# A change to a kernel

A Trainium2 kernel in raw Bass. Each change is traced through the code before it is run; then its result is given, and at the end why.

## The inputs

From the reference program:

~~~python
kernel_name = 'mk_seq_preln_d2_jaxref_r8_7f4aa4'
~~~

The reference program's inputs, by name, type and shape:

~~~text
L0_attn_inputs: float32 [2, 1024, 128]
L0_attn_W_qkv: float32 [128, 4096]
L0_attn_W_out: float32 [2048, 128]
L0_ffn_w_gate: int32 [384, 128]
L0_ffn_w_up: int32 [384, 128]
L0_ffn_w_down: int32 [128, 384]
L1_attn_Wq: float32 [128, 1024]
L1_attn_Wk: float32 [128, 1024]
L1_attn_Wv: float32 [128, 1024]
L1_attn_Wo: float32 [1024, 128]
L1_attn_bo: float32 [128]
L1_ffn_gate_w: float32 [8, 128]
L1_ffn_w1: float32 [8, 128, 128]
L1_ffn_b1: float32 [8, 128]
L1_ffn_w2: float32 [8, 128, 128]
L1_ffn_b2: float32 [8, 128]
~~~

## The kernel

This version passes the check below.

~~~python
import numpy as np
import concourse.bass as bass
from concourse import mybir
from contextlib import ExitStack
F32 = mybir.dt.float32
F32R = mybir.dt.float32r
I32 = mybir.dt.int32
ALU = mybir.AluOpType
ACT = mybir.ActivationFunctionType
AX = mybir.AxisListType
P = 128
C = 128
BATCH = 2
SEQ = 1024
TOK = BATCH * SEQ
NT = TOK // P
QT = SEQ // P
D = 64
KVH = 16
FH = 384
E = 8
LAG = 3
CAP = int(1.25 * TOK / E)
EPS = 1e-5
MASKED = -1e34
LANES = 4
def alibi_slopes(n):
    base = 2.0 ** (-2.0 ** (-(np.log2(n) - 3)))
    return (base ** np.arange(1, n + 1, dtype=np.float32)).astype(np.float32)
class Core:
    def __init__(self, nc, ctx):
        self.nc = nc
        def sb(name, shape, dt=F32):
            return ctx.enter_context(nc.sbuf_tensor(name, shape, dt))
        def ps(name, cols):
            return ctx.enter_context(nc.psum_tensor(name, [P, cols], F32))
        self.x = sb("x", [P, NT, C])
        self.ident = sb("ident", [P, P])
        self.ones_row = sb("ones_row", [1, P])
        self.scores = ps("scores", 2048)
        self.S = [self.scores[:, 0:1024], self.scores[:, 1024:2048]]
        self.TP = [ps("TP0", 512), ps("TP1", 512)]
        self.O = ps("O", 512)
        self.PJ = ps("PJ", 512)
        self.ring = [self.TP[0], self.TP[1], self.PJ]
def wait(eng, sem, value):
    if isinstance(value, int) and value <= 0:
        return
    eng.wait_ge(sem, value)
class Norm:
    def __init__(self, core, ctx, name, exact):
        nc = core.nc
        self.core, self.exact = core, exact
        def sb(n, shape, dt=F32):
            return ctx.enter_context(nc.sbuf_tensor(f"{name}_{n}", shape, dt))
        def sem(n):
            return ctx.enter_context(nc.semaphore(f"{name}_{n}"))
        self.xn = sb("xn", [P, NT, C])
        self.sum = sb("sum", [P, NT])
        self.neg_mean = sb("neg_mean", [P, NT])
        self.squares = sb("squares", [P, NT])
        self.var = sb("var", [P, NT])
        self.std = sb("std", [P, NT])
        self.rstd = sb("rstd", [P, NT])
        self.tmp = sb("tmp", [P, NT])
        if exact:
            self.xT = sb("xT", [P, TOK])
        self.summed = sem("summed")
        self.mean_ready = sem("mean_ready")
        self.squared = sem("squared")
        self.dve_done = sem("dve_done")
        self.var_ready = sem("var_ready")
        self.std_ready = sem("std_ready")
        self.xn_ready = sem("xn_ready")
        self.turned = sem("turned")
        self.rounded = sem("rounded")
        self.split = sem("split")
    STEPS = NT // LANES
    def vector(self, dve, hi=None, lo=None, loaded=None):
        nc, x = self.core.nc, self.core.x
        n = [0]
        def then(ins):
            n[0] += 1
            ins.then_inc(self.dve_done, 1)
            dve.wait_ge(self.dve_done, n[0])
        for g in range(self.STEPS + 1):
            if g < self.STEPS:
                s = slice(g * LANES, (g + 1) * LANES)
                if loaded is not None:
                    dve.wait_ge(loaded[g], 16)
                nc.vector.reduce_sum(self.sum[:, s], x[:, s, :], axis=AX.X).then_inc(self.summed, 1)
            if g >= 1:
                s = slice((g - 1) * LANES, g * LANES)
                dve.wait_ge(self.summed, g)
                nc.vector.tensor_scalar(self.neg_mean[:, s], self.sum[:, s], -1.0 / C, None, ALU.mult)\
                    .then_inc(self.mean_ready, 1)
        def var(half):
            s = slice(half * NT // 2, (half + 1) * NT // 2)
            dve.wait_ge(self.squared, (half + 1) * self.STEPS // 2)
            nc.vector.tensor_scalar(self.var[:, s], self.squares[:, s], 1.0 / C, EPS, ALU.mult, ALU.add)\
                .then_inc(self.var_ready, 1)
        def scale(half):
            s = slice(half * NT // 2, (half + 1) * NT // 2)
            dve.wait_ge(self.std_ready, half + 1)
            then(nc.vector.reciprocal(self.rstd[:, s], self.std[:, s]))
            then(nc.vector.tensor_tensor(self.tmp[:, s], self.rstd[:, s], self.rstd[:, s], ALU.mult))
            then(nc.vector.tensor_tensor(self.tmp[:, s], self.tmp[:, s], self.var[:, s], ALU.mult))
            then(nc.vector.tensor_scalar(self.tmp[:, s], self.tmp[:, s], -0.5, 1.5, ALU.mult, ALU.add))
            then(nc.vector.tensor_tensor(self.rstd[:, s], self.rstd[:, s], self.tmp[:, s], ALU.mult))
            if half == 0:
                var(1)
            for t in range(s.start, s.stop):
                tile = nc.vector.tensor_scalar(self.xn[:, t, :], x[:, t, :], self.neg_mean[:, t:t + 1],
                                               self.rstd[:, t:t + 1], ALU.add, ALU.mult)
                if t % LANES == LANES - 1:
                    tile.then_inc(self.xn_ready, 1)
        def rest(g):
            cols = slice(g * 512, (g + 1) * 512)
            dve.wait_ge(self.rounded, g + 1)
            nc.vector.tensor_tensor(lo[:, cols], self.core.TP[g % 2][:], hi[:, cols].bitcast(F32),
                                    ALU.subtract).then_inc(self.split, 1)
        var(0)
        for half in range(2):
            scale(half)
            if not self.exact:
                rest(2 * half)
                rest(2 * half + 1)
    def scalar(self, act):
        nc = self.core.nc
        def sqrt(half):
            s = slice(half * NT // 2, (half + 1) * NT // 2)
            act.wait_ge(self.var_ready, half + 1)
            nc.scalar.activation(self.std[:, s], self.var[:, s], ACT.Sqrt).then_inc(self.std_ready, 1)
        for g in range(self.STEPS):
            act.wait_ge(self.mean_ready, g + 1)
            for t in range(g * LANES, (g + 1) * LANES):
                tile = nc.scalar.activation(self.xn[:, t, :], self.core.x[:, t, :], ACT.Square,
                                            bias=self.neg_mean[:, t:t + 1], accum_out=self.squares[:, t:t + 1])
            tile.then_inc(self.squared, 1)
            if g == self.STEPS // 2:
                sqrt(0)
        sqrt(1)
    def round(self, act, hi=None):
        nc = self.core.nc
        for g in range(self.STEPS):
            act.wait_ge(self.turned, g + 1)
            out = self.xT if self.exact else hi
            nc.scalar.activation(out[:, g * 512:(g + 1) * 512], self.core.TP[g % 2][:], ACT.Copy)\
                .then_inc(self.rounded, 1)
    def tensor(self, pe, steps=range(NT // LANES)):
        nc = self.core.nc
        for g in steps:
            pe.wait_ge(self.xn_ready, g + 1)
            if g >= 2:
                pe.wait_ge(self.rounded if self.exact else self.split, g - 1)
            for n in range(LANES):
                last = nc.tensor.transpose(self.core.TP[g % 2][:, n * P:(n + 1) * P],
                                           self.xn[:, g * LANES + n, :], self.core.ident[:])
            last.then_inc(self.turned, 1)
class Attention:
    def __init__(self, core, ctx, name, nq, w_q, w_k, w_out, slopes):
        nc = core.nc
        self.core, self.nq, self.name = core, nq, name
        self.w_q, self.w_k, self.w_out, self.slopes = w_q, w_k, w_out, slopes
        self.alibi = slopes is not None
        self.pairs = nq * KVH // 2
        self.units = BATCH * self.pairs
        self.n = self.units * QT
        def sb(n, shape, dt=F32):
            return ctx.enter_context(nc.sbuf_tensor(f"{name}_{n}", shape, dt))
        def sem(n):
            return ctx.enter_context(nc.semaphore(f"{name}_{n}"))
        self.xh = sb("xh", [P, TOK], F32R)
        self.xl = sb("xl", [P, TOK], F32R)
        self.V = sb("V", [P, NT, KVH * D])
        self.rel = sb("rel", [P, SEQ])
        self.raw = [sb(f"raw{k}", [P, 2, P]) for k in range(2)]
        self.w_hi = [sb(f"w_hi{k}", [P, 2, P], F32R) for k in range(2)]
        self.w_lo = [sb(f"w_lo{k}", [P, 2, P], F32R) for k in range(2)]
        self.w_o = [sb(f"w_o{k}", [P, C]) for k in range(2)]
        self.raw_loaded = [sem(f"raw_loaded{k}") for k in range(2)]
        self.w_o_loaded = [sem(f"w_o_loaded{k}") for k in range(2)]
        self.scaled = sem("scaled")
        self.hi_ready = sem("hi_ready")
        self.w_ready = sem("w_ready")
        self.filled = sem("filled")
        self.act_moved = sem("act_moved")
        self.dve_moved = sem("dve_moved")
        self.scored = sem("scored")
        self.maxed = sem("maxed")
        self.exped = sem("exped")
        self.projects = sem("projected")
        self.split_hi = sem("split_hi")
        self.split_lo = sem("split_lo")
        self.valued = sem("valued")
        self.o_copied = sem("o_copied")
        self.recip_done = sem("recip_done")
        self.normed = sem("normed")
        self.count_ring()
    def loop_memory(self, ctx):
        nc, name = self.core.nc, self.name
        def sb(n, shape, dt=F32):
            return ctx.enter_context(nc.sbuf_tensor(f"{name}_{n}", shape, dt))
        self.Qh0, self.Ql0 = ([sb(f"{n}{k}", [P, 512], F32R) for k in range(2)] for n in ("Qh0", "Ql0"))
        self.Kh0, self.Kl0 = ([sb(f"{n}{k}", [P, 512], F32R) for k in range(2)] for n in ("Kh0", "Kl0"))
        self.Qh1, self.Ql1 = (sb(n, [P, 512], F32R) for n in ("Qh1", "Ql1"))
        self.Kh1, self.Kl1 = (sb(n, [P, 512], F32R) for n in ("Kh1", "Kl1"))
        self.prob = [[sb(f"prob{h}{i}", [P, SEQ]) for i in range(4)] for h in range(2)]
        self.neg_max = sb("neg_max", [P, 2, 4])
        self.row_sum = sb("row_sum", [P, 2, 4])
        self.recip = sb("recip", [P, 2, 4])
        self.PT = [sb(f"PT{g}", [P, 2, 4 * (g + 1), 512]) for g in range(2)]
        self.o_sb = [sb(f"o_sb{i}", [P, 512]) for i in range(2)]
    def projected(self, s):
        u, t = (s + 6) // QT, s % QT
        if t not in (0, 2) or not 0 <= u < self.units:
            return ()
        return ((u, 2), (u, 3)) if t == 0 else ((u, 0), (u, 1))
    def split_count(self, u, m):
        return 4 * u + m
    def split_of(self, u, m):
        if m == 0:
            return self.Kh0[u % 2], self.Kl0[u % 2]
        if m == 1:
            return self.Qh0[u % 2], self.Ql0[u % 2]
        return (self.Kh1, self.Kl1) if m == 2 else (self.Qh1, self.Ql1)
    def chunks(self, e):
        return range(1 if e % QT < 4 else 2) if 0 <= e < self.n else range(0)
    def values_due(self, s):
        e = s - LAG - 4
        q, part = e // 4, e % 4
        if not 0 <= q < self.n // 4 or (q % 2 == 0 and part % 2):
            return None, ()
        return q, (2 * part, 2 * part + 1) if q % 2 else (part, part + 1)
    def outed(self, s):
        for late in (7, 9):
            q = (s - LAG - late) // 4
            if 0 <= q < self.n // 4 and s == 4 * q + LAG + late and late == (9 if q % 2 else 7):
                return q
        return None
    def steps(self):
        return range(self.n + LAG + 7)
    def count_ring(self):
        self.fill, self.emptied = {}, []
        done = {"act": 0, "dve": 0}
        def add(key, engine, parts=1):
            self.fill[key] = len(self.emptied)
            done[engine] += parts
            self.emptied.append((engine, done[engine]))
        for s in self.steps():
            e = s - LAG
            for c in self.chunks(e):
                add(("turn", e, c, 0), "act")
                add(("turn", e, c, 1), "dve")
            if (q := self.outed(s)) is not None:
                add(("out", q), "dve")
    def bank(self, r):
        return self.core.ring[r % 3]
    def wait_emptied(self, eng, r):
        if r >= 0:
            engine, count = self.emptied[r]
            wait(eng, self.act_moved if engine == "act" else self.dve_moved, count)
    def last_turn(self, e, half):
        return self.fill["turn", e, self.chunks(e)[-1], half]
    def load(self, sp, p):
        raw, loaded = self.raw[p % 2], self.raw_loaded[p % 2]
        sp.dma_start(raw[:, 0, :], self.w_q[:, p * P:(p + 1) * P]).then_inc(loaded, 16)
        if self.nq == 2:
            for twice in range(2):
                sp.dma_start(raw[:, 1, twice * D:(twice + 1) * D], self.w_k[:, p * D:(p + 1) * D]).then_inc(loaded, 16)
        else:
            for half in range(2):
                sp.dma_start(raw[:, 1, half * D:(half + 1) * D],
                             self.w_k[:, (2 * p + half) * D:(2 * p + half + 1) * D]).then_inc(loaded, 16)
    def load_first(self, sp):
        self.load(sp, 0)
        self.load(sp, 1)
        self.load_out(sp, 0)
        self.load_out(sp, 1)
    def load_out(self, sp, p):
        sp.dma_start(self.w_o[p % 2][:], self.w_out[p * P:(p + 1) * P, :]).then_inc(self.w_o_loaded[p % 2], 16)
    def sync(self, sp):
        for p in range(2, self.pairs):
            sp.wait_ge(self.w_ready, p - 1)
            self.load(sp, p)
            sp.wait_ge(self.filled, self.fill["out", 2 * BATCH * (p - 2) + 3] + 1)
            self.load_out(sp, p)
    def pool_weights(self, pool, p):
        nc, k = self.core.nc, p % 2
        pool.wait_ge(self.raw_loaded[k], 48 * (p // 2 + 1))
        if self.alibi:
            for h in range(2):
                cols = self.raw[k][:, 0, h * D:(h + 1) * D]
                nc.gpsimd.tensor_scalar(cols, cols, 1.0 / float(self.slopes[2 * p + h]), 0.0, ALU.mult, ALU.add)\
                    .then_inc(self.scaled, 1)
            pool.wait_ge(self.scaled, 2 * p + 2)
        if p >= 2:
            pool.wait_ge(self.projects, self.split_count(2 * (p - 2) + 1, 3) + 1)
        nc.gpsimd.tensor_copy(self.w_hi[k][:], self.raw[k][:]).then_inc(self.hi_ready, 1)
        pool.wait_ge(self.hi_ready, p + 1)
        nc.gpsimd.tensor_tensor(self.w_lo[k][:], self.raw[k][:], self.w_hi[k][:].bitcast(F32), ALU.subtract)\
            .then_inc(self.w_ready, 1)
    def pool_first(self, pool):
        for p in range(2):
            self.pool_weights(pool, p)
    def gpsimd(self, pool):
        nc = self.core.nc
        def norm(e):
            nk = (e % QT + 1) * P
            wait(pool, self.recip_done, e + 1)
            for h in range(2):
                p = self.prob[h][e % 4][:, 0:nk]
                nc.gpsimd.tensor_scalar(p, p, self.recip[:, h, e % 4:e % 4 + 1], 0.0, ALU.mult, ALU.add)\
                    .then_inc(self.normed, 1)
        for e in range(self.n):
            p = (e + 14) // (BATCH * QT)
            if e % (BATCH * QT) == 2 and 2 <= p < self.pairs:
                self.pool_weights(pool, p)
            norm(e)
    def tensor(self, pe):
        nc, core, n = self.core.nc, self.core, self.n
        def project(u, m):
            p, b, k = u // BATCH, u % BATCH, (u // BATCH) % 2
            part, half = 1 - m % 2, m // 2
            tok = slice(b * SEQ + half * 512, b * SEQ + (half + 1) * 512)
            if m == 0:
                wait(pe, self.w_ready, p + 1)
            if half == 0:
                wait(pe, self.split_lo, self.split_count(u, m) - 2 + 1)
            elif u > 0:
                wait(pe, self.maxed, 2 * (QT * u - 1) + m % 2 + 1)
            else:
                wait(pe, self.split_lo, self.split_count(u, m) - 2 + 1)
            out = core.S[m % 2][:, 512:1024]
            nc.tensor.matmul(out, self.w_hi[k][:, part, :], self.xh[:, tok], start=True, stop=False)
            nc.tensor.matmul(out, self.w_lo[k][:, part, :], self.xh[:, tok], start=False, stop=False)
            nc.tensor.matmul(out, self.w_hi[k][:, part, :], self.xl[:, tok], start=False, stop=True)\
                .then_inc(self.projects, 1)
        def scores(s):
            u, t = s // QT, s % QT
            if t % 4 == 0:
                wait(pe, self.split_lo, self.split_count(u, 1 if t == 0 else 3) + 1)
            for c in self.chunks(s):
                if t == 4 and c == 1 and u + 1 < self.units:
                    wait(pe, self.split_lo, self.split_count(u + 1, 1) + 1)
                k0, k1 = c * 512, min((c + 1) * 512, (t + 1) * P)
                kh, kl = self.split_of(u, 2 * c)
                qh, ql = (q[:, t % 4 * P:(t % 4 + 1) * P] for q in self.split_of(u, 1 + 2 * (t // 4)))
                for i, (q, k) in enumerate(((qh, kh), (qh, kl), (ql, kh))):
                    for h in range(2):
                        if i == 0:
                            wait(pe, self.maxed, 2 * (s - 1) + h + 1)
                        rows = slice(h * D, (h + 1) * D)
                        mm = nc.tensor.matmul(core.S[h][:, k0:k1], q[rows, :], k[rows, 0:k1 - k0],
                                              start=(i == 0), stop=(i == 2))
            mm.then_inc(self.scored, 1)
        def turn(e, c):
            rs = [self.fill["turn", e, c, half] for half in range(2)]
            tiles = range(4 * c, min(4 * c + 4, e % QT + 1))
            for h in range(2):
                wait(pe, self.normed, 2 * e + h + 1)
                for k in tiles:
                    for half in range(2):
                        if h == 0 and k == tiles[0]:
                            self.wait_emptied(pe, rs[half] - 3)
                        rows, col = slice(half * D, (half + 1) * D), (h * len(tiles) + k - tiles[0]) * D
                        mm = nc.tensor.transpose(self.bank(rs[half])[:, col:col + D],
                                                 self.prob[h][e % 4][rows, k * P:(k + 1) * P], core.ident[rows, rows])
                        if h == 1 and k == tiles[-1]:
                            mm.then_inc(self.filled, 1)
        def values(q, k):
            u, g = q // 2, q % 2
            p, b = u // BATCH, u % BATCH
            if k == 0:
                for half in range(2):
                    self.wait_emptied(pe, self.last_turn(4 * q + 3, half))
                wait(pe, self.o_copied, q)
            lo = max(0, k - 4 * g) * P
            for h in range(2):
                j = p if self.nq == 2 else 2 * p + h
                mm = nc.tensor.matmul(core.O[h * D:(h + 1) * D, lo:512], self.V[:, b * QT + k, j * D:(j + 1) * D],
                                      self.PT[g][:, h, k, lo:512], start=(k == 0), stop=(k == 4 * g + 3))
            if k == 4 * g + 3:
                mm.then_inc(self.valued, 1)
        def out(q):
            p = q // 2 // BATCH
            wait(pe, self.o_copied, q + 1)
            if q % 4 == 0:
                wait(pe, self.w_o_loaded[p % 2], 16 * (p // 2 + 1))
            r = self.fill["out", q]
            self.wait_emptied(pe, r - 3)
            for k in range(4):
                mm = nc.tensor.matmul(self.bank(r)[:, k * C:(k + 1) * C], self.o_sb[q % 2][:, k * P:(k + 1) * P],
                                      self.w_o[p % 2][:], start=True, stop=True)
            mm.then_inc(self.filled, 1)
        for m in range(2):
            project(0, m)
        for s in self.steps():
            e = s - LAG
            turns = self.chunks(e)
            if 0 in turns:
                turn(e, 0)
            if s < n:
                scores(s)
            if 1 in turns:
                turn(e, 1)
            if (q := self.outed(s)) is not None:
                out(q)
            for pj in self.projected(s):
                project(*pj)
            q, tiles = self.values_due(s)
            for k in tiles:
                values(q, k)
    def scalar(self, act):
        nc, core, n = self.core.nc, self.core, self.n
        def project(u, m):
            wait(act, self.projects, self.split_count(u, m) + 1)
            nc.scalar.activation(self.split_of(u, m)[0][:], core.S[m % 2][:, 512:1024], ACT.Copy)\
                .then_inc(self.split_hi, 1)
        def exp(e, h):
            nk = (e % QT + 1) * P
            wait(act, self.maxed, 2 * e + h + 1)
            if e >= 4:
                wait(act, self.recip_done, e - 3)
            p = self.prob[h][e % 4]
            nc.scalar.activation(p[:, 0:nk], p[:, 0:nk], ACT.Exp, bias=self.neg_max[:, h, e % 4:e % 4 + 1], scale=-1.0,
                                 accum_out=self.row_sum[:, h, e % 4:e % 4 + 1]).then_inc(self.exped, 1)
        def move(e, c):
            t, r = e % QT, self.fill["turn", e, c, 0]
            nk, q0 = min(4, t + 1 - 4 * c), (t % 4) * P
            wait(act, self.filled, r + 1)
            if t % 4 == 0:
                wait(act, self.valued, e // 4 - 1)
            nc.scalar.activation(self.PT[t // 4][:, :, 4 * c:4 * c + nk, q0:q0 + D],
                                 self.bank(r)[:, 0:2 * nk * D].rearrange("p (h k q) -> p h k q", h=2, q=D), ACT.Copy)\
                .then_inc(self.act_moved, 1)
        for m in range(2):
            project(0, m)
        for s in self.steps():
            turns = self.chunks(s - LAG)
            if 0 in turns:
                move(s - LAG, 0)
            if 0 <= s - 1 < n:
                exp(s - 1, 1)
            for pj in self.projected(s - 1)[1:]:
                project(*pj)
            if 1 in turns:
                move(s - LAG, 1)
            if s < n:
                exp(s, 0)
            for pj in self.projected(s)[:1]:
                project(*pj)
            q, tiles = self.values_due(s)
            if q is not None and tiles[-1] == 4 * (q % 2) + 3:
                wait(act, self.valued, q + 1)
                if q >= 2:
                    wait(act, self.filled, self.fill["out", q - 2] + 1)
                nc.scalar.activation(self.o_sb[q % 2][:], core.O[:], ACT.Copy).then_inc(self.o_copied, 1)
    def vector(self, dve):
        nc, core, n = self.core.nc, self.core, self.n
        def project(u, m):
            hi, lo = self.split_of(u, m)
            wait(dve, self.split_hi, self.split_count(u, m) + 1)
            nc.vector.tensor_tensor(lo[:], core.S[m % 2][:, 512:1024], hi[:].bitcast(F32), ALU.subtract)\
                .then_inc(self.split_lo, 1)
        def most(s, h):
            t, p = s % QT, s // (BATCH * QT)
            nk = (t + 1) * P
            if h == 0:
                wait(dve, self.scored, s + 1)
            if s >= 4:
                wait(dve, self.filled, self.last_turn(s - 4, 1) + 1)
            if s >= 4:
                wait(dve, self.exped, 2 * (s - 4) + h + 1)
            slope = float(self.slopes[2 * p + h]) if self.alibi else 1.0
            nc.vector.tensor_tensor_reduce(
                out=self.prob[h][s % 4][:, 0:nk], in0=core.S[h][:, 0:nk], in1=self.rel[:, SEQ - nk:SEQ],
                scale=-slope / 8, scalar=3e38, op0=ALU.add, op1=ALU.min,
                accum_out=self.neg_max[:, h, s % 4:s % 4 + 1]).then_inc(self.maxed, 1)
        def move(e, c):
            t, r = e % QT, self.fill["turn", e, c, 1]
            nk, q0 = min(4, t + 1 - 4 * c), (t % 4) * P + D
            wait(dve, self.filled, r + 1)
            if t % 4 == 0:
                wait(dve, self.valued, e // 4 - 1)
            nc.vector.tensor_copy(self.PT[t // 4][:, :, 4 * c:4 * c + nk, q0:q0 + D],
                                  self.bank(r)[:, 0:2 * nk * D].rearrange("p (h k q) -> p h k q", h=2, q=D))\
                .then_inc(self.dve_moved, 1)
        def recip(e):
            wait(dve, self.exped, 2 * e + 2)
            if e >= 4:
                wait(dve, self.normed, 2 * (e - 4) + 2)
            i = e % 4
            nc.vector.reciprocal(self.recip[:, :, i:i + 1], self.row_sum[:, :, i:i + 1]).then_inc(self.recip_done, 1)
        def add(q):
            u, g = q // 2, q % 2
            r, i = self.fill["out", q], u % BATCH * QT + 4 * g
            wait(dve, self.filled, r + 1)
            if q >= 4:
                wait(dve, self.dve_moved, self.emptied[self.fill["out", q - 4]][1])
            x = core.x[:, i:i + 4, :]
            nc.vector.tensor_tensor(x, self.bank(r)[:].rearrange("p (n c) -> p n c", c=C), x, ALU.add)\
                .then_inc(self.dve_moved, 1)
        for m in range(2):
            project(0, m)
        for s in self.steps():
            for pj in self.projected(s - 1)[:1]:
                project(*pj)
            if 0 <= s - 2 < n:
                recip(s - 2)
            turns = self.chunks(s - LAG)
            if 0 in turns:
                move(s - LAG, 0)
            if s < n:
                most(s, 0)
                most(s, 1)
            if 1 in turns:
                move(s - LAG, 1)
            if (q := self.outed(s)) is not None:
                add(q)
            for pj in self.projected(s - 1)[1:]:
                project(*pj)
def attention_layer(core, name, nq, w_q, w_k, w_v, w_out, slopes, x_in=None, bo=None):
    nc = core.nc
    with ExitStack() as ctx:
        att = Attention(core, ctx, name, nq, w_q, w_k, w_out, slopes)
        with ExitStack() as c1:
            norm = Norm(core, c1, name + "_norm", exact=False)
            wv = c1.enter_context(nc.sbuf_tensor(f"{name}_wv", [P, KVH * D], F32))
            wvh = c1.enter_context(nc.sbuf_tensor(f"{name}_wvh", [P, KVH * D], F32R))
            wvl = c1.enter_context(nc.sbuf_tensor(f"{name}_wvl", [P, KVH * D], F32R))
            bo_row = c1.enter_context(nc.sbuf_tensor(f"{name}_bo", [1, C], F32))
            def sem(n):
                return c1.enter_context(nc.semaphore(f"{name}_{n}"))
            x_loaded = None if x_in is None else [sem(f"x_loaded{g}") for g in range(norm.STEPS)]
            wv_loaded, bo_loaded = sem("wv_loaded"), sem("bo_loaded")
            wv_hi, wv_lo, const_ready, const_step = sem("wv_hi"), sem("wv_lo"), sem("const_ready"), sem("const_step")
            v_done, v_act, v_dve = sem("v_done"), sem("v_act"), sem("v_dve")
            bo_wide = sem("bo_wide")
            block = c1.enter_context(nc.Block())
            @block.sync
            def _(sp):
                if x_in is not None:
                    for g in range(4):
                        sp.dma_start(core.x[:, 4 * g:4 * g + 4, :],
                                     x_in[4 * g * P:4 * (g + 1) * P, :].rearrange("(n p) c -> p n c", p=P))\
                            .then_inc(x_loaded[g], 16)
                sp.dma_start(wv[:], w_v).then_inc(wv_loaded, 16)
                att.load_first(sp)
                if bo is not None:
                    sp.dma_start(bo_row[:], bo.rearrange("(a c) -> a c", a=1)).then_inc(bo_loaded, 16)
            @block.gpsimd
            def _(pool):
                if x_in is not None:
                    nc.gpsimd.memset(core.ident[:], 0.0).then_inc(const_step, 1)
                    nc.gpsimd.memset(core.ones_row[:], 1.0).then_inc(const_step, 1)
                    pool.wait_ge(const_step, 2)
                    nc.gpsimd.affine_select(out=core.ident[:], in_=core.ident[:], compare_op=ALU.not_equal,
                                            fill=1.0, base=0, pattern=[[-1, P]], channel_multiplier=1)\
                        .then_inc(const_ready, 1)
                table = att.rel
                if att.alibi:
                    nc.gpsimd.iota(table[:], pattern=[[8, SEQ]], base=-8 * (SEQ - P), channel_multiplier=-8,
                                   allow_small_or_imprecise_dtypes=True).then_inc(const_step, 1)
                else:
                    nc.gpsimd.memset(table[:], 0.0).then_inc(const_step, 1)
                pool.wait_ge(const_step, 3 if x_in is not None else 1)
                nc.gpsimd.affine_select(out=table[:], in_=table[:], compare_op=ALU.is_ge, fill=MASKED,
                                        base=SEQ - P, pattern=[[-1, SEQ]], channel_multiplier=1)\
                    .then_inc(const_step, 1)
                pool.wait_ge(wv_loaded, 16)
                nc.gpsimd.tensor_copy(wvh[:], wv[:]).then_inc(wv_hi, 1)
                pool.wait_ge(wv_hi, 1)
                nc.gpsimd.tensor_tensor(wvl[:], wv[:], wvh[:].bitcast(F32), ALU.subtract).then_inc(wv_lo, 1)
                pool.wait_ge(const_step, 4 if x_in is not None else 2)
                att.pool_first(pool)
            @block.vector
            def _(dve):
                norm.vector(dve, att.xh, att.xl, x_loaded)
                for t in range(NT):
                    dve.wait_ge(v_done, t + 1)
                    nc.vector.tensor_copy(att.V[:, t, 512:1024], core.S[t % 2][:, 512:1024]).then_inc(v_dve, 1)
                if bo is not None:
                    dve.wait_ge(bo_wide, 1)
                    nc.vector.tensor_tensor(core.x[:], core.x[:],
                                            core.PJ[:, 0:C].unsqueeze(1).broadcast_to([P, NT, C]), ALU.add)
            @block.scalar
            def _(act):
                norm.scalar(act)
                norm.round(act, att.xh)
                act.wait_ge(wv_loaded, 16)
                for t in range(NT):
                    act.wait_ge(v_done, t + 1)
                    nc.scalar.activation(att.V[:, t, 0:512], core.S[t % 2][:, 0:512], ACT.Copy).then_inc(v_act, 1)
            @block.tensor
            def _(pe):
                if x_in is not None:
                    pe.wait_ge(const_ready, 1)
                norm.tensor(pe, range(2))
                if bo is not None:
                    pe.wait_ge(bo_loaded, 16)
                    nc.tensor.matmul(core.PJ[:, 0:C], core.ones_row[:], bo_row[:], start=True, stop=True)\
                        .then_inc(bo_wide, 1)
                pe.wait_ge(wv_lo, 1)
                for t in range(NT):
                    if t == 2:
                        norm.tensor(pe, range(2, norm.STEPS))
                    if t % LANES == 0:
                        pe.wait_ge(norm.split, t // LANES + 1)
                    if t >= 2:
                        pe.wait_ge(v_act, t - 1)
                        pe.wait_ge(v_dve, t - 1)
                    xh, xl = att.xh[:, t * P:(t + 1) * P], att.xl[:, t * P:(t + 1) * P]
                    for half in range(2):
                        cols = slice(512 * half, 512 * half + 512)
                        out = core.S[t % 2][:, cols]
                        nc.tensor.matmul(out, xh, wvh[:, cols], start=True, stop=False)
                        nc.tensor.matmul(out, xh, wvl[:, cols], start=False, stop=False)
                        mm = nc.tensor.matmul(out, xl, wvh[:, cols], start=False, stop=True)
                    mm.then_inc(v_done, 1)
        with ExitStack() as c2:
            att.loop_memory(c2)
            block = c2.enter_context(nc.Block())
            @block.sync
            def _(sp):
                att.sync(sp)
            @block.gpsimd
            def _(pool):
                att.gpsimd(pool)
            @block.scalar
            def _(act):
                att.scalar(act)
            @block.vector
            def _(dve):
                att.vector(dve)
            @block.tensor
            def _(pe):
                att.tensor(pe)
def feed_forward(core, w_gate, w_up, w_down):
    nc = core.nc
    NF = FH // P
    SCALE = float(np.float32(1.0 / 127.0))
    with ExitStack() as ctx:
        norm = Norm(core, ctx, "ffn_norm", exact=True)
        def sb(n, shape, dt=F32):
            return ctx.enter_context(nc.sbuf_tensor(f"ffn_{n}", shape, dt))
        def sem(n):
            return ctx.enter_context(nc.semaphore(f"ffn_{n}"))
        w_int = [sb(f"w_int{k}", [P, NF, P], I32) for k in range(3)]
        w_f = [sb(f"w_f{k}", [P, NF, P]) for k in range(3)]
        w_T = [sb(f"w_T{k}", [P, NF, P]) for k in range(3)]
        silu = [sb(f"silu{k}", [P, 512]) for k in range(2)]
        h = [sb(f"h{k}", [P, NF, 512]) for k in range(2)]
        loaded, dequant, turned, copied = sem("loaded"), sem("dequant"), sem("turned"), sem("copied")
        gated, upped, silued, hidden = sem("gated"), sem("upped"), sem("silued"), sem("hidden")
        downed, added = sem("downed"), sem("added")
        block = ctx.enter_context(nc.Block())
        @block.sync
        def _(sp):
            for k, w in enumerate((w_gate, w_up)):
                sp.dma_start(w_int[k][:], w.rearrange("(n f) c -> f n c", f=P)).then_inc(loaded, 16)
            sp.dma_start(w_int[2][:], w_down.rearrange("c (n f) -> c n f", f=P)).then_inc(loaded, 16)
        @block.gpsimd
        def _(pool):
            pool.wait_ge(loaded, 48)
            for k in range(3):
                nc.gpsimd.tensor_scalar(w_f[k][:], w_int[k][:], SCALE, None, ALU.mult).then_inc(dequant, 1)
        @block.tensor
        def _(pe):
            for k in range(3):
                pe.wait_ge(dequant, k + 1)
                for n in range(NF):
                    mm = nc.tensor.transpose(core.S[k % 2][:, (512 * (k // 2)) + n * P:(512 * (k // 2)) + (n + 1) * P],
                                             w_f[k][:, n, :], core.ident[:])
                mm.then_inc(turned, 1)
            norm.tensor(pe)
            pe.wait_ge(copied, 3)
            def down(c):
                pe.wait_ge(hidden, NF * (c + 1))
                if c >= 1:
                    pe.wait_ge(added, c)
                for k in range(4):
                    for f in range(NF):
                        mm = nc.tensor.matmul(core.O[:, k * C:(k + 1) * C], h[c % 2][:, f, k * P:(k + 1) * P],
                                              w_T[2][:, f, :], start=(f == 0), stop=(f == NF - 1))
                mm.then_inc(downed, 1)
            for c in range(4):
                pe.wait_ge(norm.rounded, c + 1)
                for f in range(NF):
                    u = c * NF + f
                    x = norm.xT[:, c * 512:(c + 1) * 512]
                    if u >= 2:
                        pe.wait_ge(silued, u - 1)
                        pe.wait_ge(hidden, u - 1)
                    nc.tensor.matmul(core.S[u % 2][:, 0:512], w_T[0][:, f, :], x, start=True, stop=True)\
                        .then_inc(gated, 1)
                    nc.tensor.matmul(core.S[u % 2][:, 512:1024], w_T[1][:, f, :], x, start=True, stop=True)\
                        .then_inc(upped, 1)
                if c >= 1:
                    down(c - 1)
            down(3)
        @block.scalar
        def _(act):
            norm.scalar(act)
            for k in range(3):
                act.wait_ge(turned, k + 1)
                o = 512 * (k // 2)
                nc.scalar.activation(w_T[k][:], core.S[k % 2][:, o:o + FH].rearrange("p (n c) -> p n c", c=P),
                                     ACT.Copy).then_inc(copied, 1)
            norm.round(act)
            for u in range(4 * NF):
                act.wait_ge(gated, u + 1)
                if u >= 2:
                    act.wait_ge(hidden, u - 1)
                nc.scalar.activation(silu[u % 2][:], core.S[u % 2][:, 0:512], ACT.Silu).then_inc(silued, 1)
        @block.vector
        def _(dve):
            norm.vector(dve)
            def add(c):
                dve.wait_ge(downed, c + 1)
                x = core.x[:, 4 * c:4 * c + 4, :]
                nc.vector.tensor_tensor(x, core.O[:].rearrange("p (n c) -> p n c", c=C), x, ALU.add)\
                    .then_inc(added, 1)
            for c in range(4):
                for f in range(NF):
                    u = c * NF + f
                    dve.wait_ge(silued, u + 1)
                    dve.wait_ge(upped, u + 1)
                    if c >= 2:
                        dve.wait_ge(downed, c - 1)
                    nc.vector.tensor_tensor(h[c % 2][:, f, :], core.S[u % 2][:, 512:1024], silu[u % 2][:],
                                            ALU.mult).then_inc(hidden, 1)
                if c >= 1:
                    add(c - 1)
            add(3)
def mixture(core, gate_w, w1, b1, w2, b2):
    nc = core.nc
    with ExitStack() as ctx:
        norm = Norm(core, ctx, "moe_norm", exact=True)
        def sb(n, shape, dt=F32):
            return ctx.enter_context(nc.sbuf_tensor(f"moe_{n}", shape, dt))
        factor = sb("factor", [P, NT, E])
        any_kept = sb("any_kept", [1, 1], I32)
        with ExitStack() as c1:
            def sb1(n, shape, dt=F32):
                return c1.enter_context(nc.sbuf_tensor(f"gate_{n}", shape, dt))
            def sem(n):
                return c1.enter_context(nc.semaphore(f"gate_{n}"))
            gw, gwT = sb1("gw", [E, C]), sb1("gwT", [C, E])
            ones = sb1("ones", [P, P])
            order = sb1("order", [P, E])
            probs, left, score = (sb1(n, [P, NT, E]) for n in ("probs", "left", "score"))
            first, second = sb1("first", [P, NT, E]), sb1("second", [P, NT, E])
            most, total = sb1("most", [P, NT]), sb1("total", [P, NT])
            count, keep = sb1("count", [P, E]), sb1("keep", [P, E])
            loaded, consts, gw_turned, gw_copied = sem("loaded"), sem("consts"), sem("gw_turned"), sem("gw_copied")
            logits_done, shifted, exped = sem("logits_done"), sem("shifted"), sem("exped")
            counted, summed, dve_done = sem("counted"), sem("summed"), sem("dve_done")
            block = c1.enter_context(nc.Block())
            @block.sync
            def _(sp):
                sp.dma_start(gw[:], gate_w).then_inc(loaded, 16)
            @block.gpsimd
            def _(pool):
                nc.gpsimd.memset(ones[:], 1.0).then_inc(consts, 1)
                nc.gpsimd.iota(order[:], pattern=[[-1, E]], base=E, channel_multiplier=0,
                               allow_small_or_imprecise_dtypes=True).then_inc(consts, 1)
            @block.tensor
            def _(pe):
                pe.wait_ge(loaded, 16)
                nc.tensor.transpose(core.PJ[:, 0:E], gw[:], core.ident[0:E, 0:E]).then_inc(gw_turned, 1)
                def logits(g):
                    if g == 0:
                        pe.wait_ge(gw_copied, 1)
                    pe.wait_ge(norm.rounded, g + 1)
                    for t in range(g * LANES, (g + 1) * LANES):
                        mm = nc.tensor.matmul(core.PJ[:, t * E:(t + 1) * E], norm.xT[:, t * P:(t + 1) * P],
                                              gwT[:], start=True, stop=True)
                    return mm
                for g in range(norm.STEPS):
                    norm.tensor(pe, [g])
                    if g >= 1:
                        logits(g - 1)
                logits(norm.STEPS - 1).then_inc(logits_done, 1)
                pe.wait_ge(consts, 2)
                pe.wait_ge(counted, 1)
                nc.tensor.matmul(core.O[:, 0:E], ones[:], count[:], start=True, stop=True).then_inc(summed, 1)
            @block.scalar
            def _(act):
                norm.scalar(act)
                act.wait_ge(gw_turned, 1)
                nc.scalar.activation(gwT[:], core.PJ[:, 0:E], ACT.Copy).then_inc(gw_copied, 1)
                norm.round(act)
                act.wait_ge(shifted, 1)
                nc.scalar.activation(probs[:], left[:], ACT.Exp).then_inc(exped, 1)
            @block.vector
            def _(dve):
                norm.vector(dve)
                n = [0]
                def then(ins):
                    n[0] += 1
                    ins.then_inc(dve_done, 1)
                    dve.wait_ge(dve_done, n[0])
                def by_row(ap):
                    return ap.unsqueeze(2).broadcast_to([P, NT, E])
                def by_expert(ap):
                    return ap.unsqueeze(1).broadcast_to([P, NT, E])
                logits = core.PJ[:, 0:NT * E].rearrange("p (n e) -> p n e", e=E)
                dve.wait_ge(logits_done, 1)
                then(nc.vector.reduce_max(most[:], logits, AX.X))
                nc.vector.tensor_tensor(left[:], logits, by_row(most[:]), ALU.subtract).then_inc(shifted, 1)
                dve.wait_ge(exped, 1)
                then(nc.vector.reduce_sum(total[:], probs[:], AX.X))
                then(nc.vector.reciprocal(total[:], total[:]))
                then(nc.vector.tensor_tensor(probs[:], probs[:], by_row(total[:]), ALU.mult))
                dve.wait_ge(consts, 2)
                def top(p, out):
                    then(nc.vector.reduce_max(most[:], p[:], AX.X))
                    then(nc.vector.tensor_tensor(score[:], p[:], by_row(most[:]), ALU.is_equal))
                    then(nc.vector.tensor_tensor(score[:], score[:], by_expert(order[:]), ALU.mult))
                    then(nc.vector.reduce_max(most[:], score[:], AX.X))
                    then(nc.vector.tensor_tensor(out[:], score[:], by_row(most[:]), ALU.is_equal))
                top(probs, first)
                then(nc.vector.scalar_tensor_tensor(out=left[:], in0=first[:], scalar=-2.0, in1=probs[:],
                                                    op0=ALU.mult, op1=ALU.add))
                top(left, second)
                then(nc.vector.tensor_tensor(first[:], first[:], second[:], ALU.add))
                nc.vector.reduce_sum(count[:], first[:].rearrange("p n e -> p e n"), AX.X).then_inc(counted, 1)
                then(nc.vector.tensor_tensor(probs[:], probs[:], first[:], ALU.mult))
                dve.wait_ge(summed, 1)
                then(nc.vector.tensor_scalar(keep[:], core.O[:, 0:E], float(CAP), None, ALU.is_le))
                then(nc.vector.tensor_tensor(factor[:], probs[:], by_expert(keep[:]), ALU.mult))
                then(nc.vector.reduce_max(any_kept[:], keep[0:1, :], AX.X))
        experts(core, norm.xT, factor, any_kept, w1, b1, w2, b2)
def experts(core, xT, factor, any_kept, w1, b1, w2, b2):
    nc = core.nc
    CH = 4
    with ExitStack() as ctx:
        def sb(n, shape, dt=F32):
            return ctx.enter_context(nc.sbuf_tensor(f"exp_{n}", shape, dt))
        def sem(n):
            return ctx.enter_context(nc.semaphore(f"exp_{n}"))
        w = [sb("w1", [P, P]), sb("w2", [P, P])]
        wT = [sb("w1T", [P, P]), sb("w2T", [P, P])]
        b1_col, b2_row = sb("b1", [P, 1]), sb("b2", [1, P])
        h = [sb("h0", [P, 512]), sb("h1", [P, 512])]
        loaded, turned, copied = sem("loaded"), sem("turned"), sem("copied")
        upped, silued, downed, added = sem("upped"), sem("silued"), sem("downed"), sem("added")
        out_bank = [core.O, core.PJ]
        block = ctx.enter_context(nc.Block())
        @block.sync
        def _(sp):
            kept = sp.value_load(any_kept[0:1, 0:1], min_val=0, max_val=1)
            with sp.If(kept > 0):
                def load(e):
                    wait(sp, downed, e * CH)
                    one = bass.ds(e, 1)
                    sp.dma_start(w[0][:], w1[one, :, :].rearrange("e f c -> (e f) c")).then_inc(loaded, 16)
                    sp.dma_start(w[1][:], w2[one, :, :].rearrange("e g f -> (e g) f")).then_inc(loaded, 16)
                    sp.dma_start(b1_col[:], b1[one, :].rearrange("e f -> f e")).then_inc(loaded, 16)
                    sp.dma_start(b2_row[:], b2[one, :]).then_inc(loaded, 16)
                load(0)
                with sp.Fori(1, E) as e:
                    load(e)
        @block.tensor
        def _(pe):
            kept = pe.value_load(any_kept[0:1, 0:1], min_val=0, max_val=1)
            with pe.If(kept > 0):
                def expert(e):
                    wait(pe, loaded, (e + 1) * 64)
                    for k in range(2):
                        mm = nc.tensor.transpose(core.TP[k][:, 0:P], w[k][:], core.ident[:])
                    mm.then_inc(turned, 1)
                    wait(pe, copied, e + 1)
                    def down(c):
                        wait(pe, silued, e * CH + (c + 1))
                        wait(pe, added, e * CH + (c - 1))
                        for k in range(4):
                            out = out_bank[c % 2][:, k * P:(k + 1) * P]
                            nc.tensor.matmul(out, h[c % 2][:, k * P:(k + 1) * P], wT[1][:], start=True, stop=False)
                            mm = nc.tensor.matmul(out, core.ones_row[:], b2_row[:], start=False, stop=True)
                        mm.then_inc(downed, 1)
                    for c in range(CH):
                        wait(pe, silued, e * CH + (c - 1))
                        nc.tensor.matmul(core.S[c % 2][:, 0:512], wT[0][:], xT[:, c * 512:(c + 1) * 512],
                                         start=True, stop=True).then_inc(upped, 1)
                        if c >= 1:
                            down(c - 1)
                    down(CH - 1)
                expert(0)
                with pe.Fori(1, E) as e:
                    expert(e)
        @block.scalar
        def _(act):
            kept = act.value_load(any_kept[0:1, 0:1], min_val=0, max_val=1)
            with act.If(kept > 0):
                def expert(e):
                    wait(act, turned, e + 1)
                    wait(act, downed, e * CH)
                    for k in range(2):
                        last = nc.scalar.activation(wT[k][:], core.TP[k][:, 0:P], ACT.Copy)
                    last.then_inc(copied, 1)
                    for c in range(CH):
                        wait(act, upped, e * CH + (c + 1))
                        wait(act, downed, e * CH + (c - 1))
                        nc.scalar.activation(h[c % 2][:], core.S[c % 2][:, 0:512], ACT.Silu, bias=b1_col[:, 0:1])\
                            .then_inc(silued, 1)
                expert(0)
                with act.Fori(1, E) as e:
                    expert(e)
        @block.vector
        def _(dve):
            kept = dve.value_load(any_kept[0:1, 0:1], min_val=0, max_val=1)
            with dve.If(kept > 0):
                def expert(e):
                    for c in range(CH):
                        wait(dve, downed, e * CH + (c + 1))
                        wait(dve, added, e * CH + c)
                        for k in range(4):
                            t = 4 * c + k
                            last = nc.vector.scalar_tensor_tensor(
                                out=core.x[:, t, :], in0=out_bank[c % 2][:, k * P:(k + 1) * P],
                                scalar=factor[:, t, bass.ds(e, 1)], in1=core.x[:, t, :], op0=ALU.mult, op1=ALU.add)
                        last.then_inc(added, 1)
                expert(0)
                with dve.Fori(1, E) as e:
                    expert(e)
def store(core, out):
    nc = core.nc
    with nc.semaphore("stored") as stored, nc.Block() as block:
        @block.sync
        def _(sp):
            sp.dma_start(out.rearrange("(n p) c -> p n c", p=P), core.x[:]).then_inc(stored, 16)
            sp.wait_ge(stored, 16)
def program(nc, inputs, out):
    with ExitStack() as ctx:
        core = Core(nc, ctx)
        a = inputs
        w0 = a["L0_attn_W_qkv"]
        nq0 = 2 * KVH * D
        attention_layer(core, "a0", 2, w0[:, 0:nq0], w0[:, nq0:nq0 + KVH * D], w0[:, nq0 + KVH * D:],
                        a["L0_attn_W_out"], alibi_slopes(2 * KVH),
                        x_in=a["L0_attn_inputs"].rearrange("b s c -> (b s) c"))
        feed_forward(core, a["L0_ffn_w_gate"], a["L0_ffn_w_up"], a["L0_ffn_w_down"])
        attention_layer(core, "a1", 1, a["L1_attn_Wq"], a["L1_attn_Wk"], a["L1_attn_Wv"], a["L1_attn_Wo"],
                        None, bo=a["L1_attn_bo"])
        mixture(core, a["L1_ffn_gate_w"], a["L1_ffn_w1"], a["L1_ffn_b1"], a["L1_ffn_w2"], a["L1_ffn_b2"])
        store(core, out.rearrange("b s c -> (b s) c"))
_INS = ['L0_attn_inputs', 'L0_attn_W_qkv', 'L0_attn_W_out', 'L0_ffn_w_gate', 'L0_ffn_w_up', 'L0_ffn_w_down',
        'L1_attn_Wq', 'L1_attn_Wk', 'L1_attn_Wv', 'L1_attn_Wo', 'L1_attn_bo',
        'L1_ffn_gate_w', 'L1_ffn_w1', 'L1_ffn_b1', 'L1_ffn_w2', 'L1_ffn_b2']
def kernel(**inputs):
    import concourse.bacc as bacc
    from concourse.bass_utils import run_bass_kernel_spmd
    nc = bacc.Bacc("TRN2", target_bir_lowering=False, num_devices=1,
                   dynamic_dma_scratch_size=1024)
    arrays, aps = {}, {}
    for name in _INS:
        a = np.ascontiguousarray(inputs[name])
        arrays[name] = a
        aps[name] = nc.dram_tensor(name, a.shape, mybir.dt.from_np(a.dtype), kind="ExternalInput").ap()
    out = nc.dram_tensor("out", (BATCH, SEQ, C), F32, kind="ExternalOutput").ap()
    program(nc, aps, out)
    r = run_bass_kernel_spmd(nc, [arrays], core_ids=[0])
    return r.results[0]["out"]
~~~

## The check

Each version is built for the chip and then run in the instruction-level simulator with its race detector on. The run must end, and the outputs must be finite and agree with the reference within bounds. A version can fail by a data race, a semaphore race, a deadlock, NaN or inf, wrong values, a read of memory that it has not written, or a refusal by the build. The simulator fills memory that was never written with NaN and refuses most reads of bytes that still belong to an earlier tile.

## Change 1, to the kernel above

~~~diff
--- before.py
+++ after.py
@@ -340,20 +340,28 @@
             u, t = s // QT, s % QT
             if t % 4 == 0:
                 wait(pe, self.split_lo, self.split_count(u, 1 if t == 0 else 3) + 1)
+            products = []
             for c in self.chunks(s):
-                if t == 4 and c == 1 and u + 1 < self.units:
-                    wait(pe, self.split_lo, self.split_count(u + 1, 1) + 1)
                 k0, k1 = c * 512, min((c + 1) * 512, (t + 1) * P)
                 kh, kl = self.split_of(u, 2 * c)
                 qh, ql = (q[:, t % 4 * P:(t % 4 + 1) * P] for q in self.split_of(u, 1 + 2 * (t // 4)))
-                for i, (q, k) in enumerate(((qh, kh), (qh, kl), (ql, kh))):
-                    for h in range(2):
-                        if i == 0:
-                            wait(pe, self.maxed, 2 * (s - 1) + h + 1)
-                        rows = slice(h * D, (h + 1) * D)
-                        mm = nc.tensor.matmul(core.S[h][:, k0:k1], q[rows, :], k[rows, 0:k1 - k0],
-                                              start=(i == 0), stop=(i == 2))
-            mm.then_inc(self.scored, 1)
+                products += [(c, i, q, k, k0, k1) for i, (q, k) in enumerate(((qh, kh), (qh, kl), (ql, kh)))]
+            lead = 3 if t >= 5 else 0
+            for j in range(len(products) + lead):
+                for h in range(2):
+                    i = j - lead * h
+                    if not 0 <= i < len(products):
+                        continue
+                    c, part, q, k, k0, k1 = products[i]
+                    if part == 0:
+                        wait(pe, self.maxed, 2 * (s - 1) + h + 1)
+                        if t == 4 and c == 1 and h == 0 and u + 1 < self.units:
+                            wait(pe, self.split_lo, self.split_count(u + 1, 1) + 1)
+                    rows = slice(h * D, (h + 1) * D)
+                    mm = nc.tensor.matmul(core.S[h][:, k0:k1], q[rows, :], k[rows, 0:k1 - k0],
+                                          start=(part == 0), stop=(part == 2))
+                    if i == len(products) - 1:
+                        mm.then_inc(self.scored, 1)
         def turn(e, c):
             rs = [self.fill["turn", e, c, half] for half in range(2)]
             tiles = range(4 * c, min(4 * c + 4, e % QT + 1))
@@ -466,8 +474,7 @@
         def most(s, h):
             t, p = s % QT, s // (BATCH * QT)
             nk = (t + 1) * P
-            if h == 0:
-                wait(dve, self.scored, s + 1)
+            wait(dve, self.scored, 2 * s + h + 1)
             if s >= 4:
                 wait(dve, self.filled, self.last_turn(s - 4, 1) + 1)
             if s >= 4:
~~~

### Trace

1. The diff by hunk.
   - `scores(s)`: the matmul triples are gathered in `products` as (c, part, q, k, k0, k1) and issued by a loop over j and h. Head 1 trails head 0 by `lead = 3` entries when t >= 5. It touches PSUM `core.S[0]`, `core.S[1]`, and semaphores `maxed`, `split_lo`, `scored`.
   - `split_lo` wait for t == 4: moved to part 0, c == 1, h == 0, after the `maxed` wait.
   - `scored`: incremented once per head instead of once per step.
   - `most(s, h)`: waits `scored` at 2*s+h+1 for both heads.

2. Issue order by hand.
   - t = 0 (s = 0): `chunks` gives one chunk, so there are 3 products and lead is 0. j = 0..2 each issue h0 then h1, and the increments come at j = 2, h0 then h1.
   - t = 4: 6 products, lead 0, j = 0..5, alternating heads as before.
   - t = 5 (s = 5): 6 products, lead 3, j = 0..8. j = 0..2 is h0 c0 alone. j = 3..5 is h0 c1 paired with h1 c0. j = 6..8 is h1 c1 alone. Every product runs once per head.
   - The captured k0, k1, q, k are values of the loop pass that appended them, so c0 keeps 0..512 and c1 keeps 512..(t+1)*128. The comprehension's own q and k do not leak into the other chunk.

3. Are accumulation groups still whole? Scores fill 2048 columns, so S[0] is banks 0 and 1 and S[1] is banks 2 and 3. Each (h, c) pair has its own bank, and its three parts come in order with start on part 0 and stop on part 2. In j = 3..5 the two open groups are bank 1 (h0 c1) and bank 2 (h1 c0). The Trainium skill's PSUM page says `first_mm` clears only the bank that holds the output, so neither start clears the other's bits.

4. Can row tiles collide in one bank? Head 0 uses rows 0..63 and writes banks 0 and 1 only. Head 1 uses rows 64..127 and writes banks 2 and 3 only. No bank is given matmuls from both row tiles in this loop.

5. Semaphore counts. `scored` reaches 2s before step s, then 2s+1 at head 0's last product and 2s+2 at head 1's.
   - s = 0: `most(0, 0)` waits 1 and `most(0, 1)` waits 2.
   - s = 5: they wait 11 and 12.
   - s = 255 (layer 0: 16 pairs, 32 units, n = 256): they wait 511 and 512, where the total is 512.

   Is h0's increment always first? At lead 0 it comes in the same j, ahead of h1. At lead 3 it is at j = 5 and h1's is at j = 8. The Trainium skill's TensorE page states that matmuls start and complete in program order, row-tiled ones included, so value 2s+1 can only mean head 0. No other line waits on `scored`.

6. Head 0 is now read while the PE still works on head 1. `most(s, 0)` reads `core.S[0][:, 0:nk]`, banks 0 and 1, after head 0's last matmul, whose completion covers both its chunks. The PE's remaining matmuls at j = 6..8 write bank 3, and those of j = 5 write bank 2, so the DVE read has no PE writer beside it. After scores the PE may run `turn(e, 1)`, into TP/PJ banks, then `project`. Does `project` hit bank 1 during a read? Projections fall at t = 0 and 2, where `most` reads at most 384 columns, which is bank 0 only. At t = 0, `project(u, 2)` waits `maxed` at 2*(8u-1)+1, the reader of the previous full row in S[0]; `project(u, 3)` waits one more, for S[1].

7. The next step's overwrite. scores(s) for h at part 0 waits `maxed` 2*(s-1)+h+1. At t = 5, s = 5: h0 waits 9 and writes banks 0 and 1 while `most(4, 1)` may still read banks 2 and 3; h1 waits 10 at j = 3 before touching bank 2. Each head's banks are protected by its own count.

8. The moved `split_lo` wait. At t = 4 of unit u the PE first writes banks 1 and 3, which hold projections (u+1, 0) and (u+1, 1). `split_count(u+1, 1) + 1` is 4u+6, the sixth split for u = 0. It is placed at j = 3, h = 0, before the h0 matmul into bank 1 and, on the same in-order queue, before the h1 matmul into bank 3. Lead is 0 there, so h1 c1 is not issued ahead. Steps t >= 5 follow it. Both splits are done by the DVE at step t = 3, ahead of its `most` at t = 4, so the wait can be met.

9. Did anything rest on the old, later `scored`? `most(s, 0)` writes `prob[0][s % 4]` and `neg_max`. Their old readers are held by `filled` at last_turn(s-4, 1)+1 and by `exped` 2*(s-4)+1, both kept. ACT's `exp(s, 0)` starts earlier but touches only `prob[0]`, `neg_max` and `row_sum`, with the `recip_done` wait kept. Could ACT then overwrite Kh1/Qh1 while head 1's matmuls read them? `self.split_of(u, m)[0]` is written after `projects` 4u+m+1, and `project(u, 2)` is issued on the PE after scores(8u), so every reader of unit u-1 has completed. The DVE's lo tiles follow `split_hi`, hence the same point.

10. Can the split increments deadlock? `most(s, 0)` needs only head 0 of step s. Head 1's part 0 needs `most(s-1, 1)`, which needs `scored` 2s, from PE work of step s-1, plus `filled` for turn(s-5), issued at PE step s-2. Every dependency points to an earlier item on each queue, for s = 5 and for s = 255 alike. DVE `move(e, 0)` before `most` waits a turn that the PE issues before scores.

11. Weighing. No buffer, shape or operand is new, and the matmuls keep their slices. The riskiest new access is `most(s, 0)` reading S[0] while head 1's matmuls still run. It closes by the `wait(dve, self.scored, 2 * s + h + 1)` line with separate banks for the heads and in-order PE completion. The moved `split_lo` wait still precedes both bank writes. The forecast is that the version passes.

Verdict before the run: it passes the check (chance of passing: 95 in 100).

### Result

The version passed the check. It also gave the right result on a Trainium2 chip.

## Why change 1 passed

A near version failed with a data race:

~~~text
PsumBankConflict: PSUM bank conflict (core 0): PE WRITE(scores) and the earlier DVE READ(scores) both use PSUM bank 3, partitions 0-31, and nothing orders them: the earlier instruction is DVE instruction #81 and engine PE is only synchronized with DVE instructions through #80.
Prior Instruction I-4275 : DVE TensorTensor wait:S[a0_split_hi]>=6 out=[dt.float32r@a0_Ql01_set:[[512, 128], [1, 512]]] in=[dt.float32@scores_set+1536:[[2048, 128], [1, 512]], dt.float32@a0_Qh01_set:[[512, 128], [1, 512]]] op=AluOpType.subtract  update:S[a0_split_lo]++1
[cut]
~~~

From that version to this one:

~~~diff
--- before.py
+++ after.py
@@ -356,4 +356,6 @@
                     if part == 0:
                         wait(pe, self.maxed, 2 * (s - 1) + h + 1)
+                        if t == 4 and c == 1 and h == 0 and u + 1 < self.units:
+                            wait(pe, self.split_lo, self.split_count(u + 1, 1) + 1)
                     rows = slice(h * D, (h + 1) * D)
                     mm = nc.tensor.matmul(core.S[h][:, k0:k1], q[rows, :], k[rows, 0:k1 - k0],
~~~

The place most easily broken is the first write of columns 512 onward at t == 4. Banks 1 and 3 then still hold the projections of unit u+1, which DVE reads in `project` to form the lo parts. For s = 4, head 1 waits `maxed` for 2*3+1+1 = 8, which is `most(3, 1)`. DVE issues `project(1, 1)` after that, at the end of its step 3, so `maxed` does not cover the split. Bank 1 is covered, because `project(1, 0)` precedes `most(3, 0)` on DVE.

The line `wait(pe, self.split_lo, self.split_count(u + 1, 1) + 1)` closes bank 3: it waits for 6. It sits at h == 0, ahead of both heads' writes on the same queue. The near version lacks it. Its message names the DVE subtract that waits `split_hi` >= 6 and reads `scores_set+1536`, bank 3, and says PE is synchronized only through #80, one before the reader #81.

The head split is sound for a separate reason: head 0 uses banks 0 and 1, head 1 uses banks 2 and 3, and `scored` reaches 2*s+1 with head 0's last matmul. The TensorE skill page states that matmuls complete in program order. The bank rule is in the message and the PSUM skill page.

The trace in hindsight. The forecast was right. Step 8 decided it: it counted 4u+6, 6 for u = 0, and put the wait before the writes to both bank 1 and bank 3. It did not note that `maxed` alone already covers bank 1 but leaves bank 3 open, which is what the near run shows. Step 11 ranked the head 0 read above this wait as the riskiest access. The pass agrees with steps 5, 6, 7 and 10 on counts, separate banks and progress, and the right chip result is a separate observation. No step rested on left-out lines.

To carry over. When matmul loops over heads or banks are reordered, check for each bank's first write every earlier reader on the other engine, and whether the awaited count comes after that reader: here `maxed` at 8 ends one DVE instruction before the split that reads bank 3.
